# A change to a kernel

A Trainium2 kernel in Tile for eight cores. Each change is traced through the code before it is run; then its result is given, and at the end why.

## The inputs

From the reference program:

~~~python
kernel_name = 'mk_adj_resnorm_d1_adj_r2_3b1262'
_drawn_inputs = setup_float32
def setup_float32(seed: int=0):
    np.random.seed(seed)
    _w = jnp.asarray
    def _rec_inputs():
        import jax
        import jax.numpy as jnp
        _gk = jax.random.key(0)
        x = -0.0002928 + 1 * jax.random.normal(jax.random.fold_in(_gk, 1), (16, 512, 256), jnp.float32)
        _w = (1.0 + jnp.arange(512, dtype=jnp.float32)) ** (-0.5)
        _w = _w / _w.mean()
        _pij = jnp.clip(0.015625 * _w[:, None] * _w[None, :], 0.0, 1.0)
        _a = jax.random.uniform(jax.random.fold_in(_gk, 2), (16, 512, 512)) < _pij
        _a = jnp.logical_or(_a, jnp.swapaxes(_a, -1, -2))
        _a = jnp.logical_or(_a, jnp.eye(512, dtype=bool))
        _af = _a.astype(jnp.float32)
        _af = _af * jax.random.uniform(jax.random.fold_in(_gk, 3), (16, 512, 512), jnp.float32, 0.05, 1)
        adj = _af
        return (x, adj)
    x, adj = _rec_inputs()
    def _L0_gnn_setup():
        import jax, jax.numpy as jnp
        import numpy as np
        B, N, DIN, DOUT, K = (4, 1024, 256, 256, 3)
        key = jax.random.key(0)
        ks = jax.random.split(key, 8)
        X = jax.random.normal(ks[0], (B, N, DIN), dtype=jnp.float32)
        A = jax.random.uniform(ks[1], (B, N, N), dtype=jnp.float32)
        Wv = jax.random.normal(ks[2], (DIN, DOUT), dtype=jnp.float32) * 0.02
        bv = jax.random.normal(ks[3], (DOUT,), dtype=jnp.float32) * 0.02
        aw = jax.random.normal(ks[4], (2 * DOUT, 1), dtype=jnp.float32) * 0.05
        ab = jax.random.normal(ks[5], (1,), dtype=jnp.float32) * 0.05
        Wk = jax.random.normal(ks[6], (K, DIN, DOUT), dtype=jnp.float32) * 0.02
        bk = jax.random.normal(ks[7], (K, DOUT), dtype=jnp.float32) * 0.02
        return {'X': X, 'A': A, 'Wv': Wv, 'bv': bv, 'aw': aw, 'ab': ab, 'Wk': Wk, 'bk': bk}
    _L0_gnn_all = _L0_gnn_setup()
    _L0_gnn_in = {k: v for k, v in _L0_gnn_all.items() if k in ('Wv', 'bv', 'aw', 'ab', 'Wk', 'bk')}
    del _L0_gnn_all
    return {'x': x, 'adj': adj, 'L0_gnn_Wv': _L0_gnn_in['Wv'], 'L0_gnn_bv': _L0_gnn_in['bv'], 'L0_gnn_aw': _L0_gnn_in['aw'], 'L0_gnn_ab': _L0_gnn_in['ab'], 'L0_gnn_Wk': _L0_gnn_in['Wk'], 'L0_gnn_bk': _L0_gnn_in['bk']}
def setup_float32(seed=0):
    import zlib
    import numpy as np
    out = dict(_drawn_inputs(seed))
    spreads = {}
    factors = {'L0_gnn_Wv': 4.355, 'L0_gnn_bv': 23.591, 'L0_gnn_aw': 4.428}
    for name, (base, spread) in spreads.items():
        noise = np.random.default_rng([zlib.crc32(name.encode()), seed]).standard_normal(out[name].shape)
        drawn = base * np.exp(spread * noise) if base else spread * noise
        out[name] = jnp.asarray(drawn.astype(out[name].dtype))
    for name, factor in factors.items():
        out[name] = (out[name] * factor).astype(out[name].dtype)
    return out
def setup_inputs():
    return {k: jnp.asarray(v).astype(jnp.bfloat16) for k, v in setup_float32(0).items()}
~~~

## The kernel

This version passes the check below.

~~~python
import math
from concourse import mybir
from concourse.libnrt import (
    PhysicalAddress,
    get_dma_mask_from_physical,
    logical_to_physical_core_id,
)
from concourse.masks import make_identity
F32 = mybir.dt.float32
F16 = mybir.dt.float16
BF16 = mybir.dt.bfloat16
ACT = mybir.ActivationFunctionType
ALU = mybir.AluOpType
ENG = mybir.EngineType
NB = 2
AXES = ("core_a", "core_b", "hbm")
GROUPS = ((1, 2, 3), (4, 5, 6, 7))
WAVES = ((0, 1, 1), (0, 0, 1), (0, 2, 1), (0, 3, 1), (1, 2, 1), (1, 0, 1), (1, 1, 1), (1, 3, 1))
MODE = (0, 1)
SCHEDULE = """
awb, v 1, colsa, heat2, xmm 0 1, v 0, xmm 0 0, xev 0 0:1, colsb, bmm, xev 0 1, bvc, bev:1, awc, cmm, cst, smm 0,
sj2 0, sj 0, re 0, simm 0, siev 0, z 0 0, xw 0 2 1, xwe 0 2 1, z 0 3, xw 0 2 0, xwe 0 2 0:1, xw 0 1 0, adt 0 0,
z 0 2:1, xb 0 1, xmm 1 0, xev 1 0:1, adt 0 1, xwe 0 1 0, ex 0 0, xmm 1 1, z 0 1, xw 0 1 1, xev 1 1:1, xw 0 0 0,
ex 0 1, mu 0 0, xwe 0 1 1:1, smm 1, sic 1, l1 0 0, mu 0 1, sibc 1, ex 0 2, mu 0 2, ex 0 3, xb 0 2, mu 0 3, siev 1,
sj2 1, xwe 0 0 0, l1 0 1, sj 1, l1 0 2, xb 0 0, z 1 2, re 1, xb 0 3, z 1 0, ex 1 2, ex 1 0, z 1 3, z 1 1, l1 0 3,
adt 1 1, rs 0, ri 0, y1a 0 2:2, y1 0 2:2, y1 0 1, y1 0 0, xw 0 0 1, ex 1 1, adt 1 0, y1 0 3, mu 1 1, mu 1 0, l0a 0 1,
l0a 0 0, mu 1 2, xwa 0 0, l0 0 1, l0 0 0, rm 1 0, rm 1 1, xwe 0 0 1, ex 1 3, xw 1 2 1, hxa 0 1:1, rm 1 2, mu 1 3,
hxa 0 0:1, xwa 0 1, rm 1 3, hx 0 1:1, xwe 1 2 1, mx 0 1, l0a 0 2, l0 0 2, hx 0 0:1, rs 1, xw 1 2 0, bn 0 1, ri 1,
ag 0 1, mx 0 0, hxa 0 2:1, hx 0 2:1, bc 1, ln 0 1, bn 0 0, rst 0 1, nm 0 1, rb 1, mx 0 2, xwe 1 2 0, ag 0 0, ln 0 0,
rst 0 0, lx 1 1, aln 1 0, aln 1 1, aln 1 2, nmr 0 0:1, l0a 0 3, l0 0 3, hxa 0 3:1, bn 0 2, hx 0 3:1, nm 0 0:1,
ag 0 2, l1t 1 0, aln 1 3, mx 0 3, l1t 1 1, l1t 1 2, bn 0 3, l1t 1 3, ln 0 2, rst 0 2, y1n 1 0, nm 0 2, lx 1 0 0,
ag 0 3, ln 0 3, rst 0 3, lx 1 0 2, y1n 1 1:1, l0ta 1 2, nm 0 3, l0t 1 2, relu 1 2, l0ta 1 0, l0t 1 0, mx 1 2,
relu 1 0, bn 1 2, ag 1 2, mx 1 0, lx 1 0 1, ln 1 2, rst 1 2, bn 1 0, l0ta 1 1, l0t 1 1, relu 1 1, nm 1 2, mx 1 1,
ag 1 0, bn 1 1, lx 1 0 3, l0ta 1 3, l0t 1 3, relu 1 3, ln 1 0, rst 1 0, mx 1 3, ag 1 1, ln 1 1, nm 1 0, bn 1 3,
rst 1 1, ag 1 3, ln 1 3, nm 1 1, rst 1 3, nm 1 3
"""
def input_shard_spec():
    return {"x": (AXES, None, None), "adj": (AXES, None, None)}
def kernel(tc, ins, outs):
    nc = tc.nc
    x, adj = ins["x"], ins["adj"]
    Wv, bv, aw, ab = (ins["L0_gnn_" + k] for k in ("Wv", "bv", "aw", "ab"))
    Wk, bk = ins["L0_gnn_Wk"], ins["L0_gnn_bk"]
    out = outs[0]
    rows = lambda ap: ap.rearrange("(g p u) d -> p g u d", g=2, u=2)
    blk = lambda tile: tile[:].rearrange("p (g u) d -> p g u d", g=2)
    with (
        tc.sbuf_pool(name="const", bufs=1) as const,
        tc.sbuf_pool(name="work", bufs=1) as work,
        tc.psum_pool(name="ps", bufs=3) as psp,
        tc.psum_pool(name="ps_at", bufs=2) as psa,
        tc.psum_pool(name="ps_sm", bufs=1) as pss,
        tc.psum_pool(name="ps_p1", bufs=1) as psq,
        tc.manual_schedule(engines={ENG.PE, ENG.Activation, ENG.DVE, ENG.SP}),
    ):
        V, A, P, PE = nc.vector, nc.scalar, nc.gpsimd, nc.tensor
        def ps(shape, dt, name):
            return psp.tile(shape, dt, name=name, tag="ps")
        def sm(shape, name):
            return pss.tile(shape, F32, name=name, tag="sm")
        A.preload_act_table_set("natural_log_exp_and_others")
        x_sb = [const.tile([128, 4, 256], BF16, name=f"x{b}") for b in range(NB)]
        a_sb = [const.tile([128, 4, 512], BF16, name=f"a{b}") for b in range(NB)]
        wv_sb = const.tile([128, 2, 256], BF16, name="wv")
        aw1 = const.tile([1, 512], BF16, name="aw1")
        bv1 = const.tile([1, 256], BF16, name="bv1")
        ab1 = const.tile([1, 1], BF16, name="ab1")
        wk_sb = const.tile([128, 3, 2, 256], BF16, name="wk")
        bk_sb = const.tile([3, 256], BF16, name="bk")
        wk_v = Wk[:].rearrange("k (c p) o -> p k c o", p=128)
        nc.sync.dma_start(out=aw1[:], in_=aw[:].rearrange("d one -> one d"))
        nc.sync.dma_start(out=wv_sb[:], in_=Wv[:].rearrange("(c p) o -> p c o", p=128))
        nc.sync.dma_start(out=blk(x_sb[0]), in_=rows(x[0]))
        nc.sync.dma_start(out=wk_sb[:, 1:3], in_=wk_v[:, 1:3])
        nc.sync.dma_start(out=ab1[:], in_=ab[:].unsqueeze(0))
        nc.sync.dma_start(out=bk_sb[:], in_=bk[:])
        nc.sync.dma_start(out=blk(a_sb[0]), in_=rows(adj[0]))
        nc.sync.dma_start(out=wk_sb[:, 0:1], in_=wk_v[:, 0:1])
        nc.sync.dma_start(out=blk(x_sb[1]), in_=rows(x[1]))
        nc.sync.dma_start(out=blk(a_sb[1]), in_=rows(adj[1]))
        dummy = const.tile([128, 512], BF16, name="dummy")
        V.memset(dummy[:], 0.0)
        P.dma_start(out=bv1[:], in_=bv[:].unsqueeze(0))
        ident = const.tile([128, 128], BF16, name="ident")
        make_identity(nc, ident[:])
        ident16 = const.tile([128, 128], F16, name="ident16")
        P.tensor_copy(ident16[:], ident[:])
        ones1 = const.tile([1, 128], BF16, name="ones1")
        V.memset(ones1[:], 1.0)
        ones3 = const.tile([3, 128], BF16, name="ones3")
        V.memset(ones3[:], 1.0)
        onesc = const.tile([128, 1], BF16, name="onesc")
        V.memset(onesc[:], 1.0)
        eps = const.tile([128, 1], F32, name="eps")
        V.memset(eps[:], 1e-5)
        lneps = const.tile([128, 1], F32, name="lneps")
        V.memset(lneps[:], math.log(1e-12))
        warm = ps([128, 512], F32, "warm")
        def heat(n):
            for _ in range(n):
                PE.matmul(warm[:], lhsT=dummy[:, 0:128], rhs=dummy[:], start=True, stop=True)
        bvc = const.tile([128, 2], BF16, name="bvc")
        awc = const.tile([128, 4], BF16, name="awc")
        cst = const.tile([128, 1], F32, name="cst")
        v = const.tile([128, 2, 2], F32, name="v")
        vh = const.tile([128, 2, 2], F16, name="vh")
        bias = const.tile([128, 256], BF16, name="bias")
        o_sb = [const.tile([128, 4, 256], BF16, name=f"o{b}") for b in range(NB)]
        B = {}
        OPS = {}
        def op(f):
            OPS[f.__name__.rstrip("_")] = f
            return f
        def new(shape, dt, *key):
            B[key] = work.tile(shape, dt, name="_".join(map(str, key)))
            return B[key]
        def newps(shape, dt, *key):
            B[key] = ps(shape, dt, "_".join(map(str, key)) + "_ps")
            return B[key]
        def copy(form, out, in_, act_first=True):
            (A.copy if (form == 0) == act_first else V.tensor_copy)(out, in_)
        @op
        def awb(f):
            PE.matmul(newps([128, 512], F32, "awb")[:], lhsT=ones1[:], rhs=aw1[:], start=True, stop=True)
        @op
        def colsa(f):
            cols = B["cols",] = sm([128, 6], "cols")
            for k in range(4):
                PE.matmul(cols[:, k:k + 1], lhsT=aw1[:, k * 128:(k + 1) * 128], rhs=ones1[:, 0:1], start=True, stop=True)
        @op
        def heat2(f):
            heat(2)
        @op
        def v_(f, h):
            for c in range(2):
                V.scalar_tensor_tensor(
                    out=new([128, 256], BF16, "vjunk", h, c)[:], in0=wv_sb[:, c, :], scalar=1.0,
                    in1=B["awb",][:, h * 256:(h + 1) * 256], op0=ALU.mult, op1=ALU.mult,
                    accum_out=v[:, h, c:c + 1],
                )
            V.tensor_copy(vh[:, :, h], v[:, h, :])
        @op
        def colsb(f):
            for k in range(2):
                PE.matmul(B["cols",][:, 4 + k:5 + k], lhsT=bv1[:, k * 128:(k + 1) * 128], rhs=ones1[:, 0:1], start=True, stop=True)
        @op
        def awc_(f):
            A.copy(awc[:], B["cols",][:, 0:4])
        @op
        def bvc_(f):
            A.copy(bvc[:], B["cols",][:, 4:6])
        @op
        def cmm(f):
            c_ps = B["c",] = sm([128, 1], "c_ps")
            for k in range(4):
                PE.matmul(c_ps[:], lhsT=bvc[:, k % 2:k % 2 + 1].to_broadcast([128, 128]), rhs=awc[:, k:k + 1], start=k == 0, stop=False)
            PE.matmul(c_ps[:], lhsT=ones1[:], rhs=ab1[:], start=False, stop=True)
        @op
        def cst_(f):
            V.tensor_copy(cst[:], B["c",][:])
        @op
        def bmm(f):
            PE.matmul(newps([128, 256], F32, "b")[:], lhsT=ones3[:], rhs=bk_sb[:], start=True, stop=True)
        @op
        def bev(f):
            copy(f, bias[:], B["b",][:])
        @op
        def xb(f, b, t):
            P.tensor_add(new([128, 256], BF16, "xb", b, t)[:], x_sb[b][:, t, :], bias[:])
        @op
        def xmm(f, b, c):
            xt = newps([128, 512], BF16, "xtp", b, c)
            for t in range(4):
                PE.transpose(xt[:, t * 128:(t + 1) * 128], x_sb[b][:, t, c * 128:(c + 1) * 128], ident[:])
        @op
        def xev(f, b, c):
            copy(f, new([128, 512], BF16, "xt", b, c)[:], B["xtp", b, c][:])
        @op
        def smm(f, b):
            s_ps = newps([128, 4, 2], F32, "s", b)
            for t in range(4):
                for c in range(2):
                    PE.matmul(s_ps[:, t, :], lhsT=B["xt", b, c][:, t * 128:(t + 1) * 128], rhs=vh[:, c, :], start=c == 0, stop=c == 1)
        @op
        def simm(f, b):
            si_ps = newps([128, 512], F32, "sip", b)
            for c in range(2):
                PE.matmul(si_ps[:], lhsT=vh[:, c, 1:2].to_broadcast([128, 128]), rhs=B["xt", b, c][:], start=c == 0, stop=c == 1)
        @op
        def sic(f, b):
            V.tensor_copy(new([128, 4], F16, "sic", b)[:], B["s", b][:, :, 1])
        @op
        def sibc(f, b):
            si_ps = newps([128, 512], F32, "sip", b)
            for t in range(4):
                PE.matmul(si_ps[:, t * 128:(t + 1) * 128], lhsT=B["sic", b][:, t:t + 1].to_broadcast([128, 128]), rhs=ident16[:], start=True, stop=True)
        @op
        def siev(f, b):
            copy(f, new([128, 512], F16, "si", b)[:], B["sip", b][:])
        @op
        def sj(f, b):
            V.tensor_scalar(out=new([128, 4], F32, "sj", b)[:], in0=B["s", b][:, :, 0], scalar1=cst[:], scalar2=None, op0=ALU.add)
        @op
        def sj2(f, b):
            V.tensor_scalar(out=new([128, 4], F32, "sj2", b)[:], in0=B["s", b][:, :, 0], scalar1=cst[:], scalar2=0.2, op0=ALU.add, op1=ALU.mult)
        @op
        def re(f, b):
            A.activation(new([128, 4], F32, "re", b)[:], B["s", b][:, :, 1], ACT.Exp, scale=-0.2, bias=lneps[:])
        @op
        def adt(f, b, g):
            at = psa.tile([128, 2, 512], BF16, name="at_ps")
            for u in range(2):
                for t in range(4):
                    PE.transpose(at[:, u, t * 128:(t + 1) * 128], a_sb[b][:, t, 256 * g + u:256 * (g + 1):2], ident[:])
                B["at", b, 2 * g + u] = at[:, u, :]
        @op
        def z(f, b, s):
            zt = new([128, 512], F16, "z", b, s)
            if f:
                A.activation(zt[:], B["si", b][:], ACT.Relu, bias=B["sj", b][:, s:s + 1])
            else:
                V.tensor_scalar(out=zt[:], in0=B["si", b][:], scalar1=B["sj", b][:, s:s + 1], scalar2=0.0, op0=ALU.add, op1=ALU.max)
        @op
        def ex(f, b, s):
            A.activation(new([128, 512], BF16, "e", b, s)[:], B["z", b, s][:], ACT.Exp, bias=B["sj2", b][:, s:s + 1], scale=0.8)
        @op
        def mu(f, b, s):
            V.tensor_tensor(out=new([128, 512], BF16, "al", b, s)[:], in0=B["e", b, s][:], in1=B["at", b, s], op=ALU.mult)
        @op
        def xw(f, b, k, g):
            y_ps = newps([128, 2, 256], F32, "wp", b, k, g)
            add = k == 0 and b == 1
            for u in range(2):
                t = 2 * g + u
                for c in range(2):
                    PE.matmul(y_ps[:, u, :], lhsT=B["xt", b, c][:, t * 128:(t + 1) * 128], rhs=wk_sb[:, k, c, :], start=c == 0, stop=not add and c == 1)
                if add:
                    PE.matmul(y_ps[:, u, :], lhsT=ident[:], rhs=B["xb", b, t][:], start=False, stop=True)
        @op
        def xwe(f, b, k, g):
            w = new([128, 2, 256], BF16, "w", b, k, g)
            copy(f, w[:], B["wp", b, k, g][:])
            for u in range(2):
                B["y", b, k, 2 * g + u] = w[:, u, :]
        @op
        def xwa(f, b, g):
            for t in (2 * g, 2 * g + 1):
                y = new([128, 256], BF16, "xwa", b, t)
                P.tensor_add(y[:], B["y", b, 0, t], B["xb", b, t][:])
                B["y", b, 0, t] = y[:]
        def row_sum(b, q):
            if q == 0:
                B["r", b] = sm([128, 4], "r_ps")
            for t in range(4):
                PE.matmul(B["r", b][:, t:t + 1], lhsT=B["al", b, q][:, t * 128:(t + 1) * 128], rhs=onesc[:], start=q == 0 and t == 0, stop=q == 3 and t == 3)
        @op
        def l1(f, b, q):
            row_sum(b, q)
            if q == 0:
                B["p1", b] = psq.tile([128, 4, 256], F32, name="p1", tag="p1")
            for t in range(4):
                PE.matmul(B["p1", b][:, t, :], lhsT=B["al", b, q][:, t * 128:(t + 1) * 128], rhs=B["y", b, 2, q], start=q == 0 and t % 2 == 0, stop=q == 3 and t % 2 == 1)
        @op
        def rm(f, b, q):
            row_sum(b, q)
        @op
        def rs(f, b):
            V.tensor_tensor(out=new([128, 4], F32, "rs", b)[:], in0=B["r", b][:], in1=B["re", b][:], op=ALU.add)
        @op
        def ri(f, b):
            with nc.allow_low_precision("bf16 row scale"):
                V.reciprocal(new([128, 4], BF16 if MODE[b] else F32, "ri", b)[:], B["rs", b][:])
        @op
        def y1a(f, b, t):
            A.activation(new([128, 256], BF16, "y1a", b, t)[:], B["p1", b][:, t, :], ACT.Copy, scale=B["ri", b][:, t:t + 1])
        @op
        def y1(f, b, t):
            y = new([128, 256], BF16, "y1", b, t)
            if f:
                (V if f == 1 else P).tensor_add(y[:], B["y1a", b, t][:], B["y", b, 1, t])
            else:
                V.scalar_tensor_tensor(out=y[:], in0=B["p1", b][:, t, :], scalar=B["ri", b][:, t:t + 1], in1=B["y", b, 1, t], op0=ALU.mult, op1=ALU.add)
        def half0(b, t, h):
            if h == 0:
                newps([128, 256], F32, "p0", b, t)
            for s in (2 * h, 2 * h + 1):
                PE.matmul(B["p0", b, t][:], lhsT=B["al", b, s][:, t * 128:(t + 1) * 128], rhs=B["y1", b, s][:], start=s == 0, stop=s == 3)
        @op
        def l0a(f, b, t):
            half0(b, t, 0)
        @op
        def l0(f, b, t):
            half0(b, t, 1)
        @op
        def hxa(f, b, t):
            A.activation(new([128, 256], BF16, "hxa", b, t)[:], B["p0", b, t][:], ACT.Copy, scale=B["ri", b][:, t:t + 1])
        @op
        def hx(f, b, t):
            y = new([128, 256], BF16, "hx", b, t)
            if f:
                V.tensor_add(y[:], B["hxa", b, t][:], B["y", b, 0, t])
            else:
                V.scalar_tensor_tensor(out=y[:], in0=B["p0", b, t][:], scalar=B["ri", b][:, t:t + 1], in1=B["y", b, 0, t], op0=ALU.mult, op1=ALU.add)
        @op
        def mx(f, b, t):
            V.tensor_tensor(out=new([128, 256], BF16, "h", b, t)[:], in0=B["hx", b, t][:], in1=x_sb[b][:, t, :], op=ALU.add if MODE[b] else ALU.max)
        @op
        def bc(f, b):
            p = newps([128, 512], F32, "bcp", b)
            for t in range(4):
                PE.matmul(p[:, t * 128:(t + 1) * 128], lhsT=B["ri", b][:, t:t + 1].to_broadcast([128, 128]), rhs=ident[:], start=True, stop=True)
        @op
        def rb(f, b):
            copy(f, new([128, 512], BF16, "rb", b)[:], B["bcp", b][:])
        @op
        def aln(f, b, s):
            V.tensor_tensor(out=new([128, 512], BF16, "aln", b, s)[:], in0=B["al", b, s][:], in1=B["rb", b][:], op=ALU.mult)
        @op
        def lx(f, b, k, t=None):
            if k:
                p = B["p1", b] = psq.tile([128, 4, 256], F32, name="p1", tag="p1")
            else:
                p0 = newps([128, 256], F32, "p0", b, t)
            for u in (range(4) if k else (t,)):
                o = p[:, u, :] if k else p0[:]
                for c in range(2):
                    PE.matmul(o, lhsT=B["xt", b, c][:, u * 128:(u + 1) * 128], rhs=wk_sb[:, k, c, :], start=c == 0 and (k == 0 or u % 2 == 0), stop=False)
                if k == 0:
                    PE.matmul(o, lhsT=ones3[:], rhs=bk_sb[:], start=False, stop=False)
        @op
        def l1t(f, b, q):
            for t in range(4):
                PE.matmul(B["p1", b][:, t, :], lhsT=B["aln", b, q][:, t * 128:(t + 1) * 128], rhs=B["y", b, 2, q], start=False, stop=q == 3 and t % 2 == 1)
        @op
        def y1n(f, b, g):
            w = new([128, 2, 256], BF16, "y1n", b, g)
            copy(f, w[:], B["p1", b][:, 2 * g:2 * g + 2, :])
            for u in range(2):
                B["y1", b, 2 * g + u] = w[:, u, :]
        def half0t(b, t, h):
            for s in (2 * h, 2 * h + 1):
                PE.matmul(B["p0", b, t][:], lhsT=B["aln", b, s][:, t * 128:(t + 1) * 128], rhs=B["y1", b, s], start=False, stop=s == 3)
        @op
        def l0ta(f, b, t):
            half0t(b, t, 0)
        @op
        def l0t(f, b, t):
            half0t(b, t, 1)
        @op
        def relu(f, b, t):
            y = new([128, 256], BF16, "hx", b, t)
            if f:
                V.tensor_scalar(out=y[:], in0=B["p0", b, t][:], scalar1=0.0, scalar2=None, op0=ALU.max)
            else:
                A.activation(y[:], B["p0", b, t][:], ACT.Relu)
        @op
        def bn(f, b, t):
            V.bn_stats(new([128, 6], F32, "st", b, t)[:], B["h", b, t][:])
        @op
        def ag(f, b, t):
            V.bn_aggr(new([128, 2], F32, "mv", b, t)[:], B["st", b, t][:])
        @op
        def ln(f, b, t):
            A.activation(new([128, 1], F32, "ln", b, t)[:], B["mv", b, t][:, 1:2], ACT.Ln, bias=eps[:])
        @op
        def rst(f, b, t):
            A.activation(new([128, 1], F32, "rstd", b, t)[:], B["ln", b, t][:], ACT.Exp, scale=-0.5)
        @op
        def nmr(f, b, t):
            V.scalar_tensor_tensor(out=new([128, 1], F32, "nmr", b, t)[:], in0=B["mv", b, t][:, 0:1], scalar=-1.0, in1=B["rstd", b, t][:], op0=ALU.mult, op1=ALU.mult)
        @op
        def nm(f, b, t):
            o, h = o_sb[b][:, t, :], B["h", b, t][:]
            if f:
                A.activation(o, h, ACT.Identity, bias=B["nmr", b, t][:], scale=B["rstd", b, t][:])
            else:
                V.tensor_scalar(out=o, in0=h, scalar1=B["mv", b, t][:, 0:1], scalar2=B["rstd", b, t][:], op0=ALU.subtract, op1=ALU.mult)
        heat(5)
        for entry in SCHEDULE.replace("\n", " ").split(","):
            what, _, form = entry.strip().partition(":")
            name, *idx = what.split()
            OPS[name](int(form or 0), *map(int, idx))
        NG = len(GROUPS)
        piece = lambda w: o_sb[WAVES[w][0]][:, WAVES[w][1]:WAVES[w][1] + WAVES[w][2], :].rearrange("p u d -> p (u d)")
        recv = [const.tile([128, 7, 256 * n], BF16, name=f"recv{w}") for w, (_, _, n) in enumerate(WAVES)]
        with tc.collective(replica_groups=[list(range(8))], shared_outs=[r[:] for r in recv], sems=len(WAVES) * NG) as cc:
            sem = lambda w, r: cc.sems[w * NG + [r in g for g in GROUPS].index(True)]
            for arm in tc.SwitchCoreId([ENG.Pool, ENG.SP], n=128):
                rank = arm.logical % 8
                first = arm.logical - rank
                if rank == 0:
                    cc.wait_entry_barrier(synchronizes=[r[:] for r in recv])
                    ov = out[:].rearrange("(r b) (g p u) d -> b g p r (u d)", b=NB, g=2, u=2)
                    for w, (b, t0, n) in enumerate(WAVES):
                        cols = slice(256 * (t0 % 2), 256 * (t0 % 2 + n))
                        nc.sync.dma_start(out=ov[b, t0 // 2, :, 0, cols], in_=piece(w))
                        for grp in GROUPS:
                            n_inc = sum(get_dma_mask_from_physical(logical_to_physical_core_id(first + r, 0), int(arm)).bit_count() for r in grp)
                            src = recv[w][:, grp[0] - 1:grp[-1], :]
                            cc.wait_inc(sem(w, grp[0]), n_inc, acquire=[src])
                            nc.sync.dma_start(out=ov[b, t0 // 2, :, grp[0]:grp[-1] + 1, cols], in_=src)
                else:
                    phys = logical_to_physical_core_id(first, 0)
                    pa = PhysicalAddress.from_phys(phys)
                    mask = get_dma_mask_from_physical(int(arm), phys)
                    for w in range(len(WAVES)):
                        cc.remote_dma(
                            recv[w][:, rank - 1, :], piece(w),
                            remote_sem=sem(w, rank),
                            pid=pa.pnc, routing_id=pa.rid, dma_engine_mask=mask,
                        )
~~~

## The check

Each version is built for the chip and then run in the instruction-level simulator with its race detector on. The run must end, and the outputs must be finite and agree with the reference within bounds. A version can fail by a data race, a semaphore race, a deadlock, NaN or inf, wrong values, a read of memory that it has not written, or a refusal by the build. The simulator fills memory that was never written with NaN and refuses most reads of bytes that still belong to an earlier tile. Tile gives a tile its slot at its first write; tiles of one tag take their slots in the order in which the code first writes them, while other ready work may be reordered; a deadlock over slots is found when the kernel is built.

## Change 1, to the kernel above

~~~diff
--- before.py
+++ after.py
@@ -376,6 +376,16 @@
             else:
                 V.tensor_scalar(out=o, in0=h, scalar1=B["mv", b, t][:, 0:1], scalar2=B["rstd", b, t][:], op0=ALU.subtract, op1=ALU.mult)
         heat(5)
+        q1 = const.tile([128, 512], F16, name="q1"); q2 = const.tile([128, 512], F16, name="q2")
+        q3 = const.tile([128, 512], BF16, name="q3"); qs = const.tile([128, 1], F32, name="qs")
+        V.memset(q1[:], 0.5); V.memset(qs[:], 0.5)
+        P.tensor_scalar(out=q2[:], in0=q1[:], scalar1=qs[:], scalar2=0.0, op0=ALU.add, op1=ALU.max)
+        P.tensor_tensor(out=q3[:, 0:256], in0=q1[:, 0:256], in1=dummy[:, 0:256], op=ALU.mult)
+        P.tensor_tensor(out=q2[:, 0:256], in0=q1[:, 0:256], in1=dummy[:, 256:512], op=ALU.add)
+        P.tensor_tensor(out=q2[:], in0=q3[:], in1=dummy[:], op=ALU.mult)
+        P.tensor_scalar(out=q3[:, 0:256], in0=dummy[:, 256:512], scalar1=0.0, scalar2=None, op0=ALU.max)
+        P.tensor_scalar(out=q3[:, 0:256], in0=dummy[:, 0:256], scalar1=qs[:], scalar2=qs[:], op0=ALU.subtract, op1=ALU.mult)
+        P.tensor_copy(q3[:], dummy[:])
         for entry in SCHEDULE.replace("\n", " ").split(","):
             what, _, form = entry.strip().partition(":")
             name, *idx = what.split()
~~~

### Trace

1. The diff is one hunk, placed between `heat(5)` and the SCHEDULE loop.
   - It makes four `const` tiles, each with its own name: `q1`, `q2` (F16, [128, 512]), `q3` (BF16, [128, 512]) and `qs` (F32, [128, 1]).
   - Two DVE memsets fill `q1` and `qs`.
   - Seven Pool instructions read `q1`, `qs`, `q3` and the existing `dummy`, and write `q2` and `q3`.
   - No PSUM tile, semaphore, schedule entry or index outside these tiles changes.

2. Space. Per partition the growth is 1024 + 1024 + 1024 bytes plus a padded 4-byte tile, a little over 3 KiB. Among the large existing tiles are `recv` at 8 x 3584 = 28672 bytes, `a_sb` at 8 KiB and `x_sb` at 4 KiB. The work tiles are mostly 512 or 1024 bytes each, around a hundred of them, so the sum stays far under the roughly 208 KiB usable. New names in a bufs=1 pool share no slot with another tile, so no slot cycle arises.

3. Does the rest of the kernel see these tiles? SCHEDULE ops take tiles from `B`, and the new ones are never entered there. `dummy` is only read here, as `heat` also reads it; `V.memset(dummy[:], 0.0)` wrote all 512 columns beforehand. No later op writes `dummy`, so no write race on it exists.

4. Engine legality. All operands are in SBUF, so GpSimd's lack of a PSUM port does not matter. `qs` is F32 [128, 1] and serves twice in `op0=ALU.subtract, op1=ALU.mult`, so both pointer scalars share a dtype. Mixed F16 and BF16 inputs on Pool are not ruled out by the Trainium skill. Shapes match: 512 with 512, 256 with 256.

5. First Pool line: `P.tensor_scalar(out=q2[:], in0=q1[:], scalar1=qs[:], ...)`. The DVE memsets write all of `q1` and `qs` first, and Tile generates the cross-engine wait. The result is max(0.5 + 0.5, 0) = 1.0 in columns 0..511 of `q2`.

6. Second and third lines. `out=q3[:, 0:256]` from `q1[:, 0:256]` times `dummy[:, 0:256]` gives 0.0 in columns 0..255 of `q3`, 256 of its 512 columns. Then `out=q2[:, 0:256]` from `q1` plus `dummy` gives 0.5. Every byte read so far has a writer.

7. Fourth line: `P.tensor_tensor(out=q2[:], in0=q3[:], in1=dummy[:], op=ALU.mult)`. Who wrote `q3[:, 256:512]`? The memsets name only `q1` and `qs`; line two wrote columns 0..255. The other writers of `q3` are lines five and six, again `q3[:, 0:256]`, and line seven, `P.tensor_copy(q3[:], dummy[:])`, the only one covering 256..511. It comes after the read in program order.

8. Could line seven run earlier, since Pool is missing from `manual_schedule(engines=...)` and may be reordered? Its write of `q3` follows the read in line four, a write-after-read dependency that Tile tracks, so it cannot move ahead. Columns 256..511 (512 bytes per partition) are therefore unwritten on every schedule when line four reads them.

9. Does multiplying by zero save it? Unwritten bytes are NaN in the simulator, and NaN times 0.0 is NaN, so `q2[:, 256:512]` would also become NaN if the read went through. The result goes to no output, but the instruction still executes as an unwritten read. The slot of `q3` is its own, so this is never-written memory rather than stale data.

10. Remaining Pool lines. Five and six read `dummy` and `qs` only; seven reads `dummy`. Repeated writes to `q3` are on the same engine and partitions, each Q7 core handling its own 16 partitions. Later `xb` and `xwa` adds merely queue among these ops. The collective section is untouched.

11. Weighing. The only fault is the read of `q3[:, 256:512]` in the fourth Pool line, certain on every schedule and met early in the run, before any output is formed. If the read went through, NaN in `q2` would be its consequence. The forecast is a failure reported as a read of never-written memory, with a NaN report as the alternative naming of the same event.

Verdict before the run: it reads memory that it has not written, or goes out of bounds (chance of passing: 4 in 100).

### Result

The version read memory that it had not written, or went out of bounds.

~~~text
concourse.bass_interp.WorkerFailure: Worker process crashed during simulation: 1 (exit code 1), 2 (exit code 1), 3 (exit code 1), 4 (exit code 1), 5 (exit code 1), 6 (exit code 1), 7 (exit code 1), 8 (exit code 1)
Worker 1 raised RuntimeError: Attempt to read data for sbuf tensor q3_171 (id: 34) accessed memory that's partially uninitialized
(The other workers' errors are in this exception's `raised`, and on stderr.)
~~~

## Trying a fix

Step 7 found this fault: the message's q3_171, "partially uninitialized", is `q3`, whose columns 256 to 511 have no writer before `in0=q3[:]` in the fourth Pool line. A repair can write them first; a memset beside those of `q1` and `qs` leaves all seven Pool instructions unchanged.

~~~diff
--- before.py
+++ after.py
@@ -379,5 +379,5 @@
         q1 = const.tile([128, 512], F16, name="q1"); q2 = const.tile([128, 512], F16, name="q2")
         q3 = const.tile([128, 512], BF16, name="q3"); qs = const.tile([128, 1], F32, name="qs")
-        V.memset(q1[:], 0.5); V.memset(qs[:], 0.5)
+        V.memset(q1[:], 0.5); V.memset(qs[:], 0.5); V.memset(q3[:], 0.0)
         P.tensor_scalar(out=q2[:], in0=q1[:], scalar1=qs[:], scalar2=0.0, op0=ALU.add, op1=ALU.max)
         P.tensor_tensor(out=q3[:, 0:256], in0=q1[:, 0:256], in1=dummy[:, 0:256], op=ALU.mult)
~~~

The memset covers all 512 columns of `q3`, and Tile makes the second Pool line's write and the fourth line's read follow it, so every byte read has a writer. No tile is added, so the space total stays the same, and the extra DVE instruction waits for nothing. The products are all 0.0 and reach no output. A later Pool line could still hide a refusal, but lines five to seven read only `dummy` and `qs`, both written in full. Chance of passing: 94 in 100.

The patched version passed the check.

The pass confirms that `q3` is fully written before its full-width read, and shows no second fault in the simulator; the patched version was not run on a chip. The patch cures the fault and keeps all seven Pool instructions. It gives up little: one more DVE write of `q3`, which the second Pool line's write has to follow. Another place to mend is that second line, widened to all 512 columns; no run tested it. A repair also need not write the missing columns: the fourth line could work on columns 0 to 255 alone, which was not run either. The try's "The products are all 0.0" holds for the second and fourth Pool lines only; the sixth gives (0.0 - 0.5) * 0.5 = -0.25, which line seven overwrites and which reaches no output.

## Why change 1 failed

The rule that decides the case is that a version can fail by a read of never-written memory, even where its result reaches no output. It comes from the check. Before the change none of the scratch tiles existed, and the one existing tile that they are combined with, `dummy`, was already written over all 512 columns by `V.memset(dummy[:], 0.0)`. By the code the unwritten values would have gone to `q2` alone, which no output uses.

The trace in hindsight. The forecast before the change's run was right. Step 7 decided it, by listing the writers of `q3`; step 8 closed the reordering doubt through the write-after-read dependency.

The patched version's pass settles step 4's open doubt for the simulator: mixed F16 and BF16 Pool inputs and two `qs` pointer scalars build and run.

To carry over. When instructions read a tile, list the partitions and columns of each earlier write and compare them with those of each read, even where the result reaches no output.
